# Posit-rounded convolution, two residual convolution pairs and a learned position bias

A Trainium2 kernel in raw Bass, and a series of changes to it. Each change is traced through the code, then its result is given.

Each image is folded into 4 by 2 pixel blocks so that 16 channels fill 128 partitions, and it is streamed in units of six block rows, 22 steps to a trip and six tail steps. In every step of a trip PE runs convs 4, 3, 2, 1 and 0 on units that lag by `LAG`, each into one of four PSUM pairs of two banks. ACT and DVE evacuate the pairs, round the input of conv 0 to posit values and split the other activations into `hi` and `lo`, while SP and ACT copy them shifted into the edge buffers `eq`, `elo` and `ehi`. Pool masks the padding and duplicates one row of each edge buffer for the neighbouring unit. Before the loop a small network fills `bias3`; counting semaphores, many of them with initial credits, order the engines.

## The inputs

The reference program's inputs, by name, type and shape:

~~~text
x: float32 [32, 16, 256, 256]
L0_conv_W: float32 [16, 16, 3, 3]
L0_conv_b: float32 [16]
L1_conv_w1: float32 [16, 16, 3, 3]
L1_conv_b1: float32 [16]
L1_conv_w2: float32 [16, 16, 3, 3]
L1_conv_b2: float32 [16]
L2_conv_w1: float32 [16, 16, 3, 3]
L2_conv_b1: float32 [16]
L2_conv_w2: float32 [16, 16, 3, 3]
L2_conv_b2: float32 [16]
L3_conv_W1: float32 [1, 32]
L3_conv_b1: float32 [32]
L3_conv_W2: float32 [32, 16]
L3_conv_b2: float32 [16]
L3_conv_c: float32 []
L3_conv_L_multiplier: float32 []
L3_conv_init_L: float32 []
~~~

## The kernel

This version passes the check below.

~~~python
from contextlib import ExitStack
import numpy as np
import concourse.bass as bass
from concourse import mybir
ALU = mybir.AluOpType
ACT = mybir.ActivationFunctionType
F32 = mybir.dt.float32
F32R = mybir.dt.float32r
BF16 = mybir.dt.bfloat16
U16 = mybir.dt.uint16
I32 = mybir.dt.int32
P = 128
IMAGES, CH, SIDE = 32, 16, 256
BR, BC = 4, 2
HB, WB = SIDE // BR, SIDE // BC
PITCH = WB + 2
ROWS = HB + 2
UR = 6
UN = UR * PITCH
SLOT = UN + 2
UPI = ROWS // UR
BODY = 2 * UPI
TRIPS = IMAGES // 2
UNITS = IMAGES * UPI
SHIFT = [1, 1, -1, 1, -1]
LAG = [0, 2, 3, 5, 6]
AHEAD = 2
LOADED = AHEAD + 1
STEPS = UNITS + LAG[4]
NCONV = 5
PS0, PSW = 4, 170
LN_EPS = 1e-6
RING8 = list(range(7)) * 2 + list(range(8))
EROWS = 2 * UR + 1
ACT_ORDER = ["P0", "F3", "P1", "S3hef", "P2", "S2e", "F1", "S2f", "S1hef", "F0", "S0ef"]
DVE_ORDER = ["R", "P0", "S3l", "F2", "S2hl", "P1", "P2", "S1l", "P3", "S0hl"]
POOL_ORDER = ["h2", "l2", "M3", "h3", "h1", "l3", "l1", "M2", "Q", "h0", "l0", "M1", "M0"]
PAIRS = [[0, 1, 2, 3, 0], [1, 2, 3, 1, 2]]
def active(l, s):
    return s - LAG[l] < UNITS
def bank_uses(step):
    return [(l, PAIRS[step % 2][4 - l]) for l in (4, 3, 2, 1, 0)]
def previous_use(k, l, tail):
    uses = [(j, m, p) for j in (k - 2, k - 1, k) for m, p in bank_uses(j)
            if not (tail and not active(m, UNITS + j))]
    at = [i for i, (j, m, _) in enumerate(uses) if (j, m) == (k, l)][0]
    for j, m, p in reversed(uses[:at]):
        if p == uses[at][2]:
            return m, k - j
    raise AssertionError
def build_program(nc, x, w0, ws, biases, consts, mlp, scalars, out):
    with ExitStack() as ctx:
        def sb(name, shape, dt):
            return ctx.enter_context(nc.sbuf_tensor(name, shape, dt))
        def sem(name):
            return ctx.enter_context(nc.semaphore(name))
        psum = ctx.enter_context(nc.psum_tensor("psum", [P, 4, 1024], F32))
        x_in = sb("x_in", [P, UN], F32)
        q = sb("q", [P, 2, UN], BF16)
        eq = sb("eq", [P, EROWS * PITCH], BF16)
        t02 = sb("t02", [P, max(RING8) + 1, UN], F32)
        t = [t02, sb("t1", [P, 1, UN], F32), t02, sb("t3", [P, 1, UN], F32)]
        hi = [sb(f"hi{l}", [P, 2, SLOT], F32R) for l in range(4)]
        lo = [sb(f"lo{l}", [P, 2, SLOT], F32R) for l in range(4)]
        ehi = [sb(f"ehi{l}", [P, EROWS * PITCH], F32R) for l in range(4)]
        elo = [sb(f"elo{l}", [P, EROWS * PITCH], F32R) for l in range(4)]
        o = sb("o", [P, UR * WB], F32)
        bias3 = sb("bias3", [P, HB, WB], F32)
        wq = sb("wq", [P, 3, P], BF16)
        wh = [None] + [sb(f"wh{l}", [P, 3, P], F32R) for l in range(1, NCONV)]
        wl = [None] + [sb(f"wl{l}", [P, 3, P], F32R) for l in range(1, NCONV)]
        b = sb("b", [P, NCONV], F32)
        cst = sb("cst", [P, consts.shape[1]], F32)
        zeros = sb("zeros", [P, PITCH], F32)
        scratch = sb("scratch", [P, 4, 1], F32)
        spare = sb("spare", [P, 9], F32)
        mag = sb("mag", [P, UN], F32)
        big = sb("big", [P, UN], F32)
        sgn = sb("sgn", [P, UN], BF16)
        exps = sb("exps", [P, UN], U16)
        half = sb("half", [P, UN], U16)
        rnd = sb("rnd", [P, UN], BF16)
        ml = sb("ml", [P, 3], F32)
        wm = sb("wm", [P, 2, P], F32)
        scl = sb("scl", [P, 3], F32)
        norm = sb("norm", [P, 4, HB], F32)
        absc = sb("absc", [P, 2], F32)
        ramp = big[:, 0:4 * WB].bitcast(I32)
        rel = [mag[:, 0:4 * WB], t[1][:, 0, 0:4 * WB]]
        hid = [o[:, 0:4 * WB], t[3][:, 0, 0:4 * WB]]
        consts_landed = sem("consts_landed")
        x_landed = sem("x_landed")
        mag_ready = sem("mag_ready")
        sgn_ready = sem("sgn_ready")
        clipped = sem("clipped")
        exps_ready = sem("exps_ready")
        half_ready = sem("half_ready")
        dist_ready = sem("dist_ready")
        prec_ready = sem("prec_ready")
        big_ready = sem("big_ready")
        tot_ready = sem("tot_ready")
        rnd_ready = sem("rnd_ready")
        q_ready = sem("q_ready")
        conv_done = [sem(f"conv_done{l}") for l in range(NCONV)]
        read_out = [sem(f"read_out{l}") for l in range(NCONV)]
        weights_split = sem("weights_split")
        hi_ready = [sem(f"hi_ready{l}") for l in range(4)]
        lo_ready = [sem(f"lo_ready{l}") for l in range(4)]
        ehi_ready = [sem(f"ehi_ready{l}") for l in range(4)]
        elo_landed = [sem(f"elo_landed{l}") for l in range(4)]
        ehi_twice = [sem(f"ehi_twice{l}") for l in range(4)]
        elo_twice = [sem(f"elo_twice{l}") for l in range(4)]
        eq_twice = sem("eq_twice")
        eq_landed = sem("eq_landed")
        masked = [sem(f"masked{l}") for l in range(4)]
        edge_done = [sem(f"edge_done{l}") for l in range(4)]
        out_ready = sem("out_ready")
        out_stored = sem("out_stored")
        norm_step = sem("norm_step")
        ln_step = sem("ln_step")
        ramp_ready = sem("ramp_ready")
        rel_ready = sem("rel_ready")
        log_ready = sem("log_ready")
        dist_norm = sem("dist_norm")
        hid_ready = sem("hid_ready")
        bias_mm = sem("bias_mm")
        bias_ready = sem("bias_ready")
        NCONST = 16 * (5 + NCONV)
        CHUNKS = HB // 4
        def slot(l, unit):
            return RING8[unit % BODY] if l in (0, 2) else 0
        def raw(l, count):
            return bias3[:].rearrange("p r w -> p (r w)")[:, 3 * P * l:3 * P * l + count * P]
        def ps_rows(pair):
            return psum[:, pair, PS0:PS0 + UR * PSW].rearrange("p (r w) -> p r w", w=PSW)
        def t_rows(l, unit, c0, c1):
            return t[l][:, slot(l, unit), 0:UN].rearrange("p (r w) -> p r w", w=PITCH)[:, :, c0:c1]
        o_rows = o[:].rearrange("p (r w) -> p r w", w=WB)
        def cols(l):
            return (1, 1 + WB) if SHIFT[l] == -1 or l == 0 else (0, 1 + WB)
        CREDIT = 2
        def masks(l, k):
            if l in (1, 3):
                return k + 1
            return sum((j - LAG[l]) % UPI in (0, UPI - 1) for j in range(k + 1))
        def edges(l, k):
            return sum((j - LAG[l]) % UPI in (0, UPI - 1) for j in range(k + 1))
        block = ctx.enter_context(nc.Block())
        def drive(engine, step, before=None, tail=True):
            if before:
                before()
            with engine.Fori(0, TRIPS) as trip:
                for k in range(BODY):
                    step(trip, k, False)
            if tail:
                for k in range(LAG[4]):
                    step(TRIPS, k, True)
        def runs(l, k, tail):
            return not tail or active(l, UNITS + k)
        def edge_at(unit, shift):
            return UR * (unit % 2) * PITCH + (0 if shift == 1 else PITCH)
        def edge_copies(src, dst, unit, shift):
            at = edge_at(unit, shift)
            if shift == 1:
                return [(dst[0:64, at:at + UN], src[0:64, 0:UN]), (dst[64:128, at:at + UN - 1], src[0:64, 1:UN])]
            return [(dst[64:128, at:at + UN], src[64:128, 0:UN]), (dst[0:64, at + 1:at + UN], src[64:128, 0:UN - 1])]
        def twice(unit, shift):
            return unit % 2 == (0 if shift == 1 else 1)
        def twices(l, k):
            return sum(twice(j - LAG[l], SHIFT[l + 1]) for j in range(k + 1))
        @block.sync
        def _(sp):
            def load(v0, v):
                if v >= 1:
                    sp.wait_ge(sgn_ready, v0 + v + 1)
                    sp.wait_ge(mag_ready, v0 + v + 1)
                sp.dma_start(x_in[:], x[bass.ds(v0 + v, 1), :, :].rearrange("a p n -> (a p) n")
                             ).then_inc(x_landed, 16)
            def edges_of(src, dst, unit, shift, landed):
                for d, x_ in edge_copies(src, dst, unit, shift):
                    sp.dma_start(d, x_).then_inc(landed, 16)
            load(0, 0)
            sp.dma_start(raw(0, 3), w0).then_inc(consts_landed, 16)
            for dst, src in ((cst, consts), (b, biases), (ml, mlp[:, 0:3]), (scl, scalars)):
                sp.dma_start(dst[:], src).then_inc(consts_landed, 16)
            sp.dma_start(wm[:].rearrange("p a m -> p (a m)"), mlp[:, 3:]).then_inc(consts_landed, 16)
            for l in range(1, NCONV):
                sp.dma_start(raw(l, 3), ws[l - 1]).then_inc(consts_landed, 16)
            for v in range(1, LOADED):
                load(0, v)
            sp.wait_ge(eq_landed, 16 * CREDIT)
            for v in range(AHEAD):
                sp.wait_ge(q_ready, v + 2)
                edges_of(q[:, v % 2, :], eq, v, SHIFT[0], eq_landed)
            def step(trip, k, tail):
                sp.wait_ge(out_ready, trip * BODY + k + 1)
                sp.dma_start(out[bass.ds(trip * BODY + k, 1), :, :].rearrange("a p n -> (a p) n"), o[:]
                             ).then_inc(out_stored, 16)
                if not tail:
                    load(trip * BODY, k + LOADED)
                for l in (3, 2, 1, 0):
                    if l == 0 and not tail:
                        sp.wait_ge(q_ready, trip * BODY + k + AHEAD + 2)
                        edges_of(q[:, (k + AHEAD) % 2, :], eq, k + AHEAD, SHIFT[0], eq_landed)
                    if runs(l, k, tail):
                        unit, s = k - LAG[l], SHIFT[l + 1]
                        done = trip * BODY + k + 1 + CREDIT
                        sp.wait_ge(lo_ready[l], done)
                        edges_of(lo[l][:, unit % 2, :].bitcast(F32), elo[l][:].bitcast(F32), unit, s, elo_landed[l])
            drive(sp, step)
            sp.wait_ge(out_stored, 16 * (STEPS + CREDIT))
        def reads_of(l):
            if l == 0:
                return [(q, False, wq[:, dx, :], dx) for dx in (0, 1)] + [(eq, True, wq[:, 2, :], 0)]
            hi_, lo_, ehi_, elo_ = hi[l - 1], lo[l - 1], ehi[l - 1], elo[l - 1]
            return [(hi_, False, w[l][:, dx, :], dx) for dx in (0, 1) for w in (wh, wl)] + [
                (ehi_, True, wh[l][:, 2, :], 0), (ehi_, True, wl[l][:, 2, :], 0),
                (lo_, False, wh[l][:, 0, :], 0), (lo_, False, wh[l][:, 1, :], 1), (elo_, True, wh[l][:, 2, :], 0)]
        @block.tensor
        def _(pe):
            pe.wait_ge(consts_landed, NCONST)
            for c in range(CHUNKS):
                for h in range(2):
                    pe.wait_ge(hid_ready, 2 * c + h + 1)
                    if h == 0 and c >= 2:
                        pe.wait_ge(bias_ready, c - 1)
                    mm = pe.matmul(psum[:, c % 2, 0:4 * WB], wm[:, h, :], hid[h],
                                   start=(h == 0), stop=(h == 1))
                    mm.then_inc(bias_mm, 1)
            pe.wait_ge(bias_ready, CHUNKS)
            pe.wait_ge(weights_split, 2 * (NCONV - 1))
            def step(trip, k, tail):
                for l in (4, 3, 2, 1, 0):
                    if not runs(l, k, tail):
                        continue
                    pair = PAIRS[k % 2][4 - l]
                    m, ago = previous_use(k, l, tail)
                    pe.wait_ge(read_out[m], trip * BODY + k + 1 - ago + CREDIT)
                    unit = k - LAG[l]
                    s = SHIFT[l]
                    if l == 0:
                        pe.wait_ge(q_ready, trip * BODY + k + 2 + 1)
                    c0 = cols(l)[0]
                    width = WB if l == 0 or s == -1 else PITCH
                    rows = ps_rows(pair)
                    reads = reads_of(l)
                    newest = min(k, LAG[l - 1]) if tail else k
                    this = min(k - 1, LAG[l - 1]) if s == 1 and tail else k - 1 if s == 1 else k
                    order = [(i, bank) for i in range(len(reads)) for bank in range(2)]
                    if s == 1:
                        order.sort(key=lambda ib: reads[ib[0]][1] + (reads[ib[0]][1] and ib[1]))
                    for i, bank in order:
                        src, edge, wt, dx = reads[i]
                        if src is eq:
                            pe.wait_ge(eq_landed, trip * (BODY * 32) + 32 * (k + AHEAD) + 16 * CREDIT)
                            pe.wait_ge(eq_twice, trip * (BODY // 2) + (k + AHEAD + 1) // 2)
                        elif edge:
                            n = newest if s == 1 and bank == 1 else this
                            twice_n = twices(l - 1, (n if s == 1 else n - 1) - 1) + twice(-1 - LAG[l - 1], s)
                            if src is ehi[l - 1]:
                                pe.wait_ge(ehi_ready[l - 1], trip * (BODY * 2) + 2 * (n + CREDIT))
                                pe.wait_ge(ehi_twice[l - 1], trip * (BODY // 2) + twice_n + CREDIT)
                            else:
                                pe.wait_ge(elo_landed[l - 1], trip * (BODY * 32) + 16 * (2 * n + CREDIT))
                                pe.wait_ge(elo_twice[l - 1], trip * (BODY // 2) + twice_n + CREDIT)
                        elif l:
                            pe.wait_ge((hi_ready if src is hi[l - 1] else lo_ready)[l - 1], trip * BODY + this + CREDIT)
                        if True:
                            if edge:
                                off = edge_at(unit, s) + (3 * bank + s) * PITCH + c0
                                place = src
                            else:
                                place, off = src[:, unit % 2, :], 3 * bank * PITCH + c0 + s * dx
                            if off + 3 * PITCH <= place.shape[1]:
                                rhs = place[:, off:off + 3 * PITCH].rearrange("p (r w) -> p r w", w=PITCH)[
                                    :, :, 0:width]
                            else:
                                in_row = off % PITCH
                                rhs = place[:, off - in_row:off - in_row + 3 * PITCH].rearrange(
                                    "p (r w) -> p r w", w=PITCH)[:, :, in_row:in_row + width]
                            mm = pe.matmul(rows[:, 3 * bank:3 * bank + 3, 0:width], wt, rhs,
                                           start=(i == 0), stop=(i == len(reads) - 1))
                    mm.then_inc(conv_done[l], 1)
            drive(pe, step)
        def split(engine, copy, l, trip, k, parts):
            unit = k - LAG[l]
            src = t[l][:, slot(l, unit), :]
            low = lo[l][:, unit % 2, 0:UN]
            done = trip * BODY + k + 1 + CREDIT
            for n, part in enumerate(parts):
                if part in "l":
                    engine.wait_ge(hi_ready[l], done)
                elif n == 0:
                    engine.wait_ge(read_out[l], done)
                    engine.wait_ge(masked[l], trip * masks(l, BODY - 1) + masks(l, k) + CREDIT)
                if part == "h":
                    copy(hi[l][:, unit % 2, 0:UN], src).then_inc(hi_ready[l], 1)
                elif part in "ef":
                    d, x_ = edge_copies(src, ehi[l], unit, SHIFT[l + 1])["ef".index(part)]
                    copy(d, x_).then_inc(ehi_ready[l], 1)
                else:
                    engine.tensor_tensor(low, src, hi[l][:, unit % 2, 0:UN].bitcast(F32), ALU.subtract
                                         ).then_inc(lo_ready[l], 1)
        @block.scalar
        def _(act):
            def posit(v0, v, part):
                done = v0 + v + 1
                src, n = x_in[:], UN
                if part == 0:
                    act.wait_ge(x_landed, v0 * 16 + 16 * (v + 1))
                    act.wait_ge(q_ready, done)
                    act.activation(mag[:, 0:n], src, ACT.Abs, scale=2.0).then_inc(mag_ready, 1)
                elif part == 1:
                    act.activation(sgn[:, 0:n], src, ACT.Sign).then_inc(sgn_ready, 1)
                else:
                    act.wait_ge(half_ready, done + 1)
                    act.activation(half[:, 0:n], half[:, 0:n], ACT.Abs, bias=cst[:, C_MID:C_MID + 1]
                                   ).then_inc(dist_ready, 1)
            def before():
                act.wait_ge(consts_landed, NCONST)
                n = 3 * P
                act.activation(sgn[:, 0:n], raw(0, 3), ACT.Sign).then_inc(sgn_ready, 1)
                act.activation(mag[:, 0:n], raw(0, 3), ACT.Abs, scale=2.0).then_inc(mag_ready, 1)
                act.wait_ge(half_ready, 1)
                act.activation(half[:, 0:n], half[:, 0:n], ACT.Abs, bias=cst[:, C_MID:C_MID + 1]
                               ).then_inc(dist_ready, 1)
                for v in range(AHEAD):
                    for part in range(3):
                        posit(0, v, part)
                act.activation(absc[:, 0:1], scl[:, 0:1], ACT.Abs).then_inc(ln_step, 1)
                act.activation(absc[:, 1:2], scl[:, 1:2], ACT.Abs, scale=scl[:, 2:3]).then_inc(ln_step, 1)
                act.wait_ge(norm_step, 1)
                act.wait_ge(ln_step, 2)
                act.activation(norm[:, 1, :], norm[:, 0, :], ACT.Ln, scale=absc[:, 0:1], bias=cst[:, C_ONE:C_ONE + 1]
                               ).then_inc(ln_step, 1)
                for c in range(CHUNKS):
                    for h in range(2):
                        i = 2 * c + h
                        act.wait_ge(rel_ready, i + 1)
                        act.activation(rel[h], rel[h], ACT.Ln, scale=absc[:, 0:1],
                                       bias=cst[:, C_ONE:C_ONE + 1]).then_inc(log_ready, 1)
                        act.wait_ge(dist_norm, i + 1)
                        if i >= 2:
                            act.wait_ge(bias_mm, i - 1)
                        act.activation(hid[h], rel[h], ACT.Relu, scale=ml[:, 0:1], bias=ml[:, 1:2]
                                       ).then_inc(hid_ready, 1)
            def evacuate(l, trip, k):
                unit = k - LAG[l]
                c0, c1 = cols(l)
                act.wait_ge(conv_done[l], trip * BODY + k + 1)
                if l == 0:
                    act.wait_ge(read_out[4], trip * BODY + k + CREDIT)
                src = ps_rows(PAIRS[k % 2][4 - l])[:, :, 0:c1 - c0]
                act.activation(t_rows(l, unit, c0, c1), src, ACT.Identity if l == 0 else ACT.Relu,
                               bias=b[:, l:l + 1], scale=0.25 if l == 0 else 1.0).then_inc(read_out[l], 1)
            def copy(dst, src):
                return act.activation(dst, src, ACT.Copy)
            def step(trip, k, tail):
                for task in ACT_ORDER:
                    kind, n = task[0], int(task[1])
                    if kind == "P":
                        if not tail:
                            posit(trip * BODY, k + AHEAD, n)
                    elif runs(n, k, tail):
                        if kind == "F":
                            evacuate(n, trip, k)
                        else:
                            split(act, copy, n, trip, k, task[2:])
            drive(act, step, before)
        @block.vector
        def _(dve):
            def posit(n, dst, done):
                for part in range(4):
                    posit_part(part, n, dst, done)
            def posit_part(part, n, dst, done, step=None):
                if part == 3:
                    posit_round(n, dst, done, step)
                else:
                    (posit_exponent, posit_precision, posit_add)[part](n, dst, done)
            def posit_exponent(n, dst, done):
                dve.wait_ge(mag_ready, done + 1)
                dve.tensor_scalar(mag[:, 0:n], mag[:, 0:n], 2.0 ** -11, 2.0 ** 13, ALU.max, ALU.min
                                  ).then_inc(clipped, 1)
                dve.wait_ge(clipped, done + 1)
                high = mag[:].bitcast(U16).rearrange("p (n e) -> p n e", e=2)[:, 0:n, 1]
                dve.tensor_scalar(exps[:, 0:n], high, 0x7F80, None, ALU.bitwise_and).then_inc(exps_ready, 1)
                dve.wait_ge(exps_ready, done + 1)
                dve.tensor_scalar(half[:, 0:n], exps[:, 0:n], 1, 0x3F80, ALU.logical_shift_right,
                                  ALU.bitwise_and).then_inc(half_ready, 1)
            def posit_precision(n, dst, done):
                dve.wait_ge(dist_ready, done + 1)
                dve.tensor_scalar(half[:, 0:n], half[:, 0:n], 145.5 * 128, 150.0 * 128, ALU.add, ALU.min
                                  ).then_inc(prec_ready, 1)
                dve.wait_ge(prec_ready, done + 1)
                dve.scalar_tensor_tensor(big[:, 0:n], half[:, 0:n].bitcast(BF16), 1.0, exps[:, 0:n].bitcast(BF16),
                                         ALU.add, ALU.mult).then_inc(big_ready, 1)
            def posit_add(n, dst, done):
                dve.wait_ge(big_ready, done + 1)
                dve.tensor_tensor(mag[:, 0:n], mag[:, 0:n], big[:, 0:n], ALU.add).then_inc(tot_ready, 1)
            def posit_round(n, dst, done, step=None):
                dve.wait_ge(tot_ready, done + 1)
                dve.tensor_tensor(rnd[:, 0:n], mag[:, 0:n], big[:, 0:n], ALU.subtract).then_inc(rnd_ready, 1)
                dve.wait_ge(rnd_ready, done + 1)
                dve.wait_ge(sgn_ready, done + 1)
                if step is not None:
                    dve.wait_ge(conv_done[0], step + 1)
                dve.tensor_tensor(dst, rnd[:, 0:n], sgn[:, 0:n], ALU.mult).then_inc(q_ready, 1)
            def before():
                dve.wait_ge(consts_landed, NCONST)
                posit(3 * P, wq[:].rearrange("p a m -> p (a m)"), 0)
                for v in range(AHEAD):
                    posit(UN, q[:, v % 2, :], v + 1)
                for l in range(1, NCONV):
                    both = raw(l, 3).rearrange("p (a m) -> p a m", m=P)
                    dve.tensor_copy(wh[l][:], both).then_inc(weights_split, 1)
                    dve.wait_ge(weights_split, 2 * l - 1)
                    dve.tensor_tensor(wl[l][:], both[:, 0:3, :], wh[l][:, 0:3, :].bitcast(F32), ALU.subtract
                                      ).then_inc(weights_split, 1)
                dve.memset(eq[:], 0.0).then_inc(eq_landed, 16 * CREDIT)
                dve.wait_ge(ln_step, 2)
                dve.tensor_scalar(norm[:, 0, :], cst[:, C_ROW:C_ROW + HB], absc[:, 1:2], None, ALU.max
                                  ).then_inc(norm_step, 1)
                dve.wait_ge(ln_step, 3)
                dve.tensor_scalar(norm[:, 2, :], norm[:, 1, :], LN_EPS, None, ALU.add).then_inc(norm_step, 1)
                dve.wait_ge(norm_step, 2)
                dve.reciprocal(norm[:, 3, :], norm[:, 2, :]).then_inc(norm_step, 1)
                dve.wait_ge(norm_step, 3)
                dve.wait_ge(ramp_ready, 1)
                def distance(c):
                    for h in range(2):
                        if c >= 1:
                            dve.wait_ge(hid_ready, 2 * (c - 1) + h + 1)
                        base = cst[:, C_REL + 2 * c + h:C_REL + 2 * c + h + 1]
                        dve.tensor_scalar(rel[h], ramp, base, 0.0, ALU.add, ALU.max
                                          ).then_inc(rel_ready, 1)
                        dve.wait_ge(log_ready, 2 * c + h + 1)
                        for r in range(4):
                            m = dve.tensor_scalar(rel[h][:, r * WB:(r + 1) * WB], rel[h][:, r * WB:(r + 1) * WB],
                                                  norm[:, 3, 4 * c + r:4 * c + r + 1], None, ALU.mult)
                        m.then_inc(dist_norm, 1)
                for c in range(CHUNKS):
                    distance(c)
                    dve.wait_ge(bias_mm, 2 * c + 2)
                    dve.tensor_scalar(bias3[:, 4 * c:4 * c + 4, :], psum[:, c % 2, 0:4 * WB].rearrange(
                        "p (r w) -> p r w", w=WB), ml[:, 2:3], None, ALU.add).then_inc(bias_ready, 1)
                dve.wait_ge(bias_ready, CHUNKS)
                for l in range(4):
                    if l != 2:
                        dve.memset(t[l][:], 0.0).then_inc(read_out[l], CREDIT)
                    dve.memset(hi[l][:].bitcast(F32), 0.0).then_inc(hi_ready[l], CREDIT)
                    dve.memset(lo[l][:].bitcast(F32), 0.0).then_inc(lo_ready[l], CREDIT)
                    dve.memset(ehi[l][:].bitcast(F32), 0.0).then_inc(ehi_ready[l], 2 * CREDIT)
                    dve.memset(elo[l][:].bitcast(F32), 0.0).then_inc(elo_landed[l], 16 * CREDIT)
                    dve.memset(spare[:, l:l + 1], 0.0).then_inc(ehi_twice[l], CREDIT)
                    dve.memset(spare[:, 5 + l:6 + l], 0.0).then_inc(elo_twice[l], CREDIT)
                dve.memset(spare[:, 4:5], 0.0).then_inc(read_out[2], CREDIT)
                dve.memset(zeros[:], 0.0).then_inc(read_out[4], CREDIT)
                dve.memset(o[:], 0.0).then_inc(out_stored, 16 * CREDIT)
                for l in range(NCONV):
                    dve.wait_ge(read_out[l], CREDIT)
                for l in range(4):
                    dve.wait_ge(hi_ready[l], CREDIT)
                    dve.wait_ge(lo_ready[l], CREDIT)
                    dve.wait_ge(ehi_ready[l], 2 * CREDIT)
                dve.wait_ge(weights_split, 2 * (NCONV - 1))
                dve.wait_ge(out_stored, 16 * CREDIT)
                dve.wait_ge(bias_ready, CHUNKS)
            def residual(trip, k):
                unit = k - LAG[2]
                dve.wait_ge(conv_done[2], trip * BODY + k + 1)
                dve.scalar_tensor_tensor(t_rows(2, unit, 1, 1 + WB), ps_rows(PAIRS[k % 2][2])[:, :, 0:WB],
                                         b[:, 2:3], t_rows(0, unit, 1, 1 + WB), ALU.add, ALU.add
                                         ).then_inc(read_out[2], 1)
            def result(trip, k):
                unit = k - LAG[4]
                dve.wait_ge(conv_done[4], trip * BODY + k + 1)
                dve.wait_ge(out_stored, trip * (BODY * 16) + 16 * (k + CREDIT))
                dve.scalar_tensor_tensor(o_rows, ps_rows(PAIRS[k % 2][0])[:, :, 0:WB], b[:, 4:5],
                                         t_rows(2, unit, 1, 1 + WB), ALU.add, ALU.add).then_inc(read_out[4], 1)
                ui = unit % UPI
                r0, r1 = (1 if ui == 0 else 0), (UR - 1 if ui == UPI - 1 else UR)
                g = UR * ui - 1
                dve.wait_ge(read_out[4], trip * BODY + k + 1 + CREDIT)
                dve.tensor_tensor(o_rows[:, r0:r1, :], o_rows[:, r0:r1, :], bias3[:, g + r0:g + r1, :],
                                  ALU.add).then_inc(out_ready, 1)
            def copy(dst, src):
                return dve.tensor_copy(dst, src)
            def step(trip, k, tail):
                where, done = q[:, (k + AHEAD) % 2, :], trip * BODY + k + AHEAD + 1
                for task in DVE_ORDER:
                    kind, n = task[0], int((task + "0")[1])
                    if kind == "R":
                        result(trip, k)
                    elif kind == "P":
                        if not tail:
                            posit_part(n, UN, where, done, trip * BODY + k)
                    elif runs(n, k, tail):
                        if kind == "F":
                            residual(trip, k)
                        else:
                            split(dve, copy, n, trip, k, task[2:])
            drive(dve, step, before)
        @block.gpsimd
        def _(pool):
            def before():
                pool.wait_ge(q_ready, AHEAD + 1)
                pool.iota(ramp, pattern=[[BR, 4], [-BC, WB]], base=0, channel_multiplier=0).then_inc(ramp_ready, 1)
                pool.wait_ge(consts_landed, NCONST)
                pool.wait_ge(read_out[4], CREDIT)
                for l in range(4):
                    pool.wait_ge(read_out[l], CREDIT)
                    pool.tensor_tensor(scratch[:, l, :], zeros[:, 0:1], zeros[:, 0:1], ALU.mult).then_inc(masked[l], CREDIT)
                pool.wait_ge(eq_landed, 16 * (2 * AHEAD + CREDIT))
                for v in range(0, AHEAD, 2):
                    row_twice(eq, v, SHIFT[0]).then_inc(eq_twice, 1)
            def mask(l, trip, k):
                    unit = k - LAG[l]
                    ui = unit % UPI
                    rows = t_rows(l, unit, 0, PITCH)
                    if l in (0, 2):
                        if ui in (0, UPI - 1):
                            r = 0 if ui == 0 else UR - 1
                            pool.wait_ge(read_out[l], trip * BODY + k + 1 + CREDIT)
                            pool.tensor_tensor(rows[:, r, :], zeros[:], zeros[:], ALU.mult).then_inc(masked[l], 1)
                    else:
                        pool.wait_ge(read_out[l], trip * BODY + k + 1 + CREDIT)
                        edge = rows[:, :, 0:WB + 1:WB]
                        mask = cst[:, C_EDGE:C_EDGE + 2 * UR].rearrange("p (r e) -> p r e", e=2)
                        first = pool.tensor_tensor(edge, edge, mask, ALU.mult)
                        if ui == 0:
                            first.then_inc(edge_done[l], 1)
                            pool.wait_ge(edge_done[l], trip * 4 + edges(l, k))
                            pool.tensor_tensor(rows[:, 0, :], rows[:, 0, :], cst[:, C_TOP:C_TOP + PITCH], ALU.mult).then_inc(masked[l], 1)
                        elif ui == UPI - 1:
                            first.then_inc(edge_done[l], 1)
                            pool.wait_ge(edge_done[l], trip * 4 + edges(l, k))
                            pool.tensor_tensor(rows[:, UR - 2, :], rows[:, UR - 2, :], cst[:, C_BOTTOM:C_BOTTOM + PITCH],
                                               ALU.mult).then_inc(masked[l], 1)
                        else:
                            first.then_inc(masked[l], 1)
            def row_twice(src, unit, shift):
                at, to = (0, 2 * UR) if shift == 1 else (2 * UR, 0)
                row = src[:, at * PITCH:(at + 1) * PITCH]
                other = src[:, to * PITCH:(to + 1) * PITCH]
                if src is eq:
                    return pool.tensor_tensor(other, row, zeros[:].bitcast(BF16)[:, 0:PITCH], ALU.add)
                return pool.tensor_tensor(other, row.bitcast(F32), zeros[:], ALU.add)
            def twice_hi(l, trip, k):
                if twice(k - LAG[l], SHIFT[l + 1]):
                    pool.wait_ge(ehi_ready[l], trip * (2 * BODY) + 2 * (k + 1 + CREDIT))
                    row_twice(ehi[l], k - LAG[l], SHIFT[l + 1]).then_inc(ehi_twice[l], 1)
            def twice_lo(l, trip, k):
                if twice(k - LAG[l], SHIFT[l + 1]):
                    pool.wait_ge(elo_landed[l], trip * (32 * BODY) + 16 * (2 * (k + 1) + CREDIT))
                    row_twice(elo[l], k - LAG[l], SHIFT[l + 1]).then_inc(elo_twice[l], 1)
            def twice_q(trip, v):
                if twice(v, SHIFT[0]):
                    pool.wait_ge(eq_landed, trip * (32 * BODY) + 16 * (2 * (v + 1) + CREDIT))
                    row_twice(eq, v, SHIFT[0]).then_inc(eq_twice, 1)
            def step(trip, k, tail):
                for task in POOL_ORDER:
                    kind, l = task[0], int((task + "0")[1])
                    if kind == "Q":
                        if not tail:
                            twice_q(trip, k - 1 + AHEAD)
                    elif kind == "M":
                        if runs(l, k, tail):
                            mask(l, trip, k)
                    elif runs(l, k - 1, tail):
                        {"h": twice_hi, "l": twice_lo}[kind](l, trip, k - 1)
            drive(pool, step, before)
C_MID, C_ONE, C_EDGE = 0, 1, 2
C_ROW = C_EDGE + 2 * UR
C_REL = C_ROW + HB
C_TOP = C_REL + 2 * (HB // 4)
C_BOTTOM = C_TOP + PITCH
C_END = C_BOTTOM + PITCH
def constants():
    c = np.zeros((P, C_END), np.float32)
    c[:, C_MID] = -63.5 * 128
    c[:, C_ONE] = 1.0
    p = np.arange(P)
    r, par = p // 32, p % 32 // 16
    for row in range(UR):
        c[:, C_EDGE + 2 * row] = par == 1
        c[:, C_EDGE + 2 * row + 1] = par == 0
    for g in range(HB):
        c[:, C_ROW + g] = BR * g + r
    c[:, C_TOP:C_TOP + PITCH] = (r == 3)[:, None]
    c[:, C_BOTTOM:C_BOTTOM + PITCH] = (r < 3)[:, None]
    for n in range(HB // 4):
        for h in range(2):
            c[:, C_REL + 2 * n + h] = 16 * n + r - h
    return c
def banded(w, shift):
    m = np.zeros((4, P, P), w.dtype)
    base = 0 if shift == 1 else 2
    for read in range(4):
        dy, dx = shift * (read // 2), shift * (read % 2)
        for r in range(BR):
            for c in range(BC):
                for r2 in range(BR):
                    for c2 in range(BC):
                        ky = BR * dy + r - r2 + base
                        kx = BC * dx + c - c2 + base
                        if 0 <= ky < 3 and 0 <= kx < 3:
                            i, j = (r * BC + c) * CH, (r2 * BC + c2) * CH
                            m[read, i:i + CH, j:j + CH] = w[:, :, ky, kx].T
    return m
def with_edges(m, shift):
    e = np.zeros_like(m[0])
    if shift == 1:
        e[0:64], e[64:128] = m[2][0:64], m[3][0:64]
    else:
        e[64:128], e[0:64] = m[2][64:128], m[3][64:128]
    return np.stack([m[0], m[1], e])
def flat(m):
    return np.ascontiguousarray(m.transpose(1, 0, 2)).reshape(P, -1)
def kernel(**inputs):
    import concourse.bacc as bacc
    from concourse.bass_utils import run_bass_kernel_spmd
    a = {n: np.ascontiguousarray(v) for n, v in inputs.items()}
    f = np.float32
    x = a["x"]
    padded = np.zeros((IMAGES, CH, BR * (ROWS - 1), BC * (PITCH - 1)), x.dtype)
    padded[:, :, 1:1 + SIDE, 1:1 + SIDE] = x
    blocks = padded.reshape(IMAGES, CH, ROWS - 1, BR, PITCH - 1, BC).transpose(3, 5, 1, 0, 2, 4)
    stream = np.zeros((P, IMAGES, ROWS, PITCH), x.dtype)
    stream[:, :, 1:, 1:] = blocks.reshape(P, IMAGES, ROWS - 1, PITCH - 1)
    xs = np.zeros((UNITS + LOADED, P, UN), x.dtype)
    xs[:UNITS] = stream.reshape(P, UNITS, UN).transpose(1, 0, 2)
    names = ["L0_conv_b", "L1_conv_b1", "L1_conv_b2", "L2_conv_b1", "L2_conv_b2"]
    biases = np.stack([np.tile(a[n], BR * BC) for n in names], axis=1)
    weights = ["L0_conv_W", "L1_conv_w1", "L1_conv_w2", "L2_conv_w1", "L2_conv_w2"]
    wb = [banded(a[n], s) for n, s in zip(weights, SHIFT)]
    wb = [flat(with_edges(m, s)) for m, s in zip(wb, SHIFT)]
    hidden = a["L3_conv_W1"].shape[1]
    mlp = np.zeros((P, 3 + 2 * P), x.dtype)
    mlp[:, 0] = np.tile(a["L3_conv_W1"][0], BR)
    mlp[:, 1] = np.tile(a["L3_conv_b1"], BR)
    mlp[:, 2] = np.tile(a["L3_conv_b2"], BR * BC)
    for h in range(2):
        for r in range(BR):
            at = 3 + h * P + (r * BC + h) * CH
            mlp[r * hidden:(r + 1) * hidden, at:at + CH] = a["L3_conv_W2"]
    scalars = np.stack([np.broadcast_to(a[n], (P,)) for n in
                        ("L3_conv_c", "L3_conv_L_multiplier", "L3_conv_init_L")], axis=1)
    arrays = {"in_x": xs, "in_w0": wb[0], "in_b": np.ascontiguousarray(biases), "in_const": constants(),
              "in_mlp": mlp, "in_scalars": np.ascontiguousarray(scalars)}
    for l in range(1, NCONV):
        arrays[f"in_w{l}"] = wb[l]
    nc = bacc.Bacc("TRN2", target_bir_lowering=False, num_devices=1)
    aps = {n: nc.dram_tensor(n, v.shape, mybir.dt.from_np(v.dtype), kind="ExternalInput").ap()
           for n, v in arrays.items()}
    out = nc.dram_tensor("out", (STEPS, P, UR * WB), F32, kind="ExternalOutput").ap()
    build_program(nc, aps["in_x"], aps["in_w0"], [aps[f"in_w{l}"] for l in range(1, NCONV)], aps["in_b"],
                  aps["in_const"], aps["in_mlp"], aps["in_scalars"], out)
    got = run_bass_kernel_spmd(nc, [arrays], core_ids=[0]).results[0]["out"]
    y = got[LAG[4]:].reshape(IMAGES, UPI, P, UR, WB).transpose(0, 2, 1, 3, 4).reshape(IMAGES, P, ROWS, WB)
    y = y[:, :, 1:1 + HB, :].reshape(IMAGES, BR, BC, CH, HB, WB).transpose(0, 3, 4, 1, 5, 2)
    return np.ascontiguousarray(y).reshape(IMAGES, CH, SIDE, SIDE)
~~~

## The check

Each version is built for the chip and then run in the instruction-level simulator with its race detector on. The run must end, and the outputs must be finite and agree with the reference within bounds. A version can fail by a data race (a PSUM bank conflict among them), a semaphore race, a deadlock, NaN or inf, wrong values, a read of memory that it has not written, or a refusal by the build. The simulator fills memory that was never written with NaN and refuses most reads of bytes that still belong to an earlier tile.

## Change 1, to the kernel above

~~~diff
--- before.py
+++ after.py
@@ -33,8 +33,8 @@
 RING8 = list(range(7)) * 2 + list(range(8))
 EROWS = 2 * UR + 1
 ACT_ORDER = ["P0", "F3", "P1", "S3hef", "P2", "S2e", "F1", "S2f", "S1hef", "F0", "S0ef"]
-DVE_ORDER = ["R", "P0", "S3l", "F2", "S2hl", "P1", "P2", "S1l", "P3", "S0hl"]
-POOL_ORDER = ["h2", "l2", "M3", "h3", "h1", "l3", "l1", "M2", "Q", "h0", "l0", "M1", "M0"]
+DVE_ORDER = ["R", "P0", "S3l", "F2", "S2hl", "P1", "P2", "S1l", "S0hl"]
+POOL_ORDER = ["M3", "h3", "h2", "h1", "h0", "M2", "l3", "l2", "l1", "l0", "M1", "Q", "M0"]
 PAIRS = [[0, 1, 2, 3, 0], [1, 2, 3, 1, 2]]
 def active(l, s):
     return s - LAG[l] < UNITS
@@ -199,7 +199,7 @@
                 if not tail:
                     load(trip * BODY, k + LOADED)
                 for l in (3, 2, 1, 0):
-                    if l == 0 and not tail:
+                    if l == 1 and not tail:
                         sp.wait_ge(q_ready, trip * BODY + k + AHEAD + 2)
                         edges_of(q[:, (k + AHEAD) % 2, :], eq, k + AHEAD, SHIFT[0], eq_landed)
                     if runs(l, k, tail):
@@ -370,13 +370,13 @@
         @block.vector
         def _(dve):
             def posit(n, dst, done):
-                for part in range(4):
+                for part in range(3):
                     posit_part(part, n, dst, done)
             def posit_part(part, n, dst, done, step=None):
-                if part == 3:
+                if part == 2:
                     posit_round(n, dst, done, step)
                 else:
-                    (posit_exponent, posit_precision, posit_add)[part](n, dst, done)
+                    (posit_exponent, posit_precision)[part](n, dst, done)
             def posit_exponent(n, dst, done):
                 dve.wait_ge(mag_ready, done + 1)
                 dve.tensor_scalar(mag[:, 0:n], mag[:, 0:n], 2.0 ** -11, 2.0 ** 13, ALU.max, ALU.min
@@ -394,10 +394,9 @@
                 dve.wait_ge(prec_ready, done + 1)
                 dve.scalar_tensor_tensor(big[:, 0:n], half[:, 0:n].bitcast(BF16), 1.0, exps[:, 0:n].bitcast(BF16),
                                          ALU.add, ALU.mult).then_inc(big_ready, 1)
-            def posit_add(n, dst, done):
+            def posit_round(n, dst, done, step=None):
                 dve.wait_ge(big_ready, done + 1)
                 dve.tensor_tensor(mag[:, 0:n], mag[:, 0:n], big[:, 0:n], ALU.add).then_inc(tot_ready, 1)
-            def posit_round(n, dst, done, step=None):
                 dve.wait_ge(tot_ready, done + 1)
                 dve.tensor_tensor(rnd[:, 0:n], mag[:, 0:n], big[:, 0:n], ALU.subtract).then_inc(rnd_ready, 1)
                 dve.wait_ge(rnd_ready, done + 1)
@@ -562,7 +561,7 @@
                     kind, l = task[0], int((task + "0")[1])
                     if kind == "Q":
                         if not tail:
-                            twice_q(trip, k - 1 + AHEAD)
+                            twice_q(trip, k + AHEAD)
                     elif kind == "M":
                         if runs(l, k, tail):
                             mask(l, trip, k)
~~~

The change folds `posit_add` into `posit_round`, reorders Pool's tasks so that `M3` comes first, sends the `eq` copies before layer 1's `elo` copies, and duplicates the `eq` row one step earlier. Two things are to be checked: whether the `ehi_twice[2]` and `elo_twice[2]` counts that conv 3 needs never depend on `M3`'s `read_out[3]` wait, and whether `Q`'s `eq_landed` wait can be met before `M0`.

At step 0 conv 3 reads `ehi[2]` with `s` = 1. Its first edge matmul has `n` = -1, so `twices` gives 0 and `twice(-1 - LAG[l - 1], s)` is `twice(-4, 1)`, which is 1. PE waits for `ehi_twice[2]` >= 0 + 1 + 2 = 3. DVE's `spare` memset supplies 2. The third count is Pool's `h2` of step 0, which handles unit -4; `l2` is the same for `elo_twice[2]`. Both now stand behind `M3`, which waits for `read_out[3]` >= 3 against a credit of 2.

At step 0 `Q` waits for `eq_landed` >= 128: 32 of credit, 64 for units 0 and 1, 32 for unit 2. SP sends unit 2 after `out_ready`, `load`'s waits on `sgn_ready` and `mag_ready`, `lo_ready[3]`, `lo_ready[2]` and `q_ready` >= 4, none of which needs `M0`. That wait adds no circle.

The missing `read_out[3]` count is ACT's `F3`, which waits for `conv_done[3]` >= 1. That increment sits on conv 3's last matmul, behind PE's wait for 3. Pool waits for ACT, ACT for PE, and PE for `h2` behind `M3`, so step 0 never ends.

Verdict: it deadlocks.

Result: the version deadlocked.

~~~text
DeadlockException: Deadlock detected!
simulate(): machine quiescent with 12 timeline(s) still parked — deadlock:
  Core 0: PE waits for PL, PL waits for ACT, ACT waits for PE.
  The program has branches, so an instruction said to be still to come may never run.
  Core 0: PE is stuck at I-974 (Matmult, kernel.py:281): ehi_twice2 (Sem142) is 2 and must be >= 3. PL I-8340 (TensorTensor, kernel.py:546) would add 1, but comes 2 instructions after I-8334, where PL is stuck; 12 more instructions would add to it.
  Core 0: PL is stuck at I-8334 (TensorTensor, kernel.py:528): read_out3 (Sem121) is 2 and must be >= 3. ACT I-5997 (Activation, kernel.py:354) would add 1, but ACT is stuck at it; 26 more instructions would add to it.
  Core 0: ACT is stuck at I-5997 (Activation, kernel.py:354): conv_done3 (Sem116) is 0
~~~

## Change 2, to the kernel above

~~~diff
--- before.py
+++ after.py
@@ -166,6 +166,14 @@
             return [(dst[64:128, at:at + UN], src[64:128, 0:UN]), (dst[0:64, at + 1:at + UN], src[64:128, 0:UN - 1])]
         def twice(unit, shift):
             return unit % 2 == (0 if shift == 1 else 1)
+        def row_copies(src, dst, shift):
+            if shift == 1:
+                at = 2 * UR * PITCH
+                return [(dst[0:64, at:at + PITCH], src[0:64, 0:PITCH]),
+                        (dst[64:128, at:at + PITCH - 1], src[0:64, 1:PITCH])]
+            at = (UR - 1) * PITCH
+            return [(dst[64:128, 0:PITCH], src[64:128, at:at + PITCH]),
+                    (dst[0:64, 1:PITCH], src[64:128, at:at + PITCH - 1])]
         def twices(l, k):
             return sum(twice(j - LAG[l], SHIFT[l + 1]) for j in range(k + 1))
         @block.sync
@@ -179,6 +187,9 @@
             def edges_of(src, dst, unit, shift, landed):
                 for d, x_ in edge_copies(src, dst, unit, shift):
                     sp.dma_start(d, x_).then_inc(landed, 16)
+                if twice(unit, shift):
+                    for d, x_ in row_copies(src, dst, shift):
+                        sp.dma_start(d, x_).then_inc(landed, 16)
             load(0, 0)
             sp.dma_start(raw(0, 3), w0).then_inc(consts_landed, 16)
             for dst, src in ((cst, consts), (b, biases), (ml, mlp[:, 0:3]), (scl, scalars)):
~~~

The change adds `row_copies`, two further DMAs that `edges_of` issues for every unit for which `twice` holds, each raising the same `landed` semaphore by 16. Two things are to be checked: whether each wait on `eq_landed` and `elo_landed` is met only once the copies it stands for have landed, and whether the row that `row_copies` writes is ordered against Pool's `row_twice` on that row.

The memset of `eq` gives `eq_landed` 32. For unit 0 `twice(0, 1)` holds, so `edges_of` now issues four DMAs, worth 64; unit 1 issues two, worth 32. SP starts unit 1 after only `q_ready` >= 3, so all six can be in flight. Pool's `before` still waits for `16 * (2 * AHEAD + CREDIT)` = 96, which is any four of the six. Unit 0's four meet it with unit 1 still moving; the two row copies and unit 1's two meet it with unit 0's block copies outstanding. The Trainium skill's page "DMA: Bandwidth & Descriptors" says that nothing orders DMAs across the 16 engines. `row_twice` then reads row 0, which those block copies write. The `elo_landed` waits also assume 32 per unit, while every second unit adds 64.

For shift 1 `row_copies` writes row 12, at `2 * UR * PITCH`, and `row_twice` has `to` = `2 * UR`, the same row. Only that `eq_landed` wait stands between them, and it can pass with the row copies outstanding. This second fault lies behind the ambiguous wait, which is met first.

Verdict: it fails with a semaphore race.

Result: the version failed with a semaphore race.

~~~text
SemaphoreRace: Pool (I-8445) waits for semaphore $149 eq_landed >= 96, which can be met by SP (I-71) (incremented it to 48), SP (I-72) (incremented it to 64), SP (I-73) (incremented it to 80), SP (I-74) (incremented it to 96) and also by SP (I-73) (incremented it to 80), SP (I-74) (incremented it to 96), SP (I-76) (incremented it to 112), SP (I-77) (incremented it to 128): on hardware the wait may pass after either.
~~~

## Change 3, to the kernel above

~~~diff
--- before.py
+++ after.py
@@ -335,10 +335,11 @@
                                ).then_inc(ln_step, 1)
                 for c in range(CHUNKS):
                     for h in range(2):
-                        i = 2 * c + h
-                        act.wait_ge(rel_ready, i + 1)
+                        act.wait_ge(rel_ready, 2 * c + h + 1)
                         act.activation(rel[h], rel[h], ACT.Ln, scale=absc[:, 0:1],
                                        bias=cst[:, C_ONE:C_ONE + 1]).then_inc(log_ready, 1)
+                    for h in range(2):
+                        i = 2 * c + h
                         act.wait_ge(dist_norm, i + 1)
                         if i >= 2:
                             act.wait_ge(bias_mm, i - 1)
@@ -426,42 +427,46 @@
                 dve.reciprocal(norm[:, 3, :], norm[:, 2, :]).then_inc(norm_step, 1)
                 dve.wait_ge(norm_step, 3)
                 dve.wait_ge(ramp_ready, 1)
-                def distance(c):
+                def distances(c):
                     for h in range(2):
                         if c >= 1:
                             dve.wait_ge(hid_ready, 2 * (c - 1) + h + 1)
                         base = cst[:, C_REL + 2 * c + h:C_REL + 2 * c + h + 1]
-                        dve.tensor_scalar(rel[h], ramp, base, 0.0, ALU.add, ALU.max
-                                          ).then_inc(rel_ready, 1)
+                        dve.tensor_scalar(rel[h], ramp, base, 0.0, ALU.add, ALU.max).then_inc(rel_ready, 1)
+                def normalize(c):
+                    for h in range(2):
                         dve.wait_ge(log_ready, 2 * c + h + 1)
                         for r in range(4):
                             m = dve.tensor_scalar(rel[h][:, r * WB:(r + 1) * WB], rel[h][:, r * WB:(r + 1) * WB],
                                                   norm[:, 3, 4 * c + r:4 * c + r + 1], None, ALU.mult)
                         m.then_inc(dist_norm, 1)
-                for c in range(CHUNKS):
-                    distance(c)
+                def add_b2(c):
                     dve.wait_ge(bias_mm, 2 * c + 2)
                     dve.tensor_scalar(bias3[:, 4 * c:4 * c + 4, :], psum[:, c % 2, 0:4 * WB].rearrange(
                         "p (r w) -> p r w", w=WB), ml[:, 2:3], None, ALU.add).then_inc(bias_ready, 1)
+                for c in range(CHUNKS):
+                    distances(c)
+                    if c >= 1:
+                        add_b2(c - 1)
+                    normalize(c)
+                add_b2(CHUNKS - 1)
                 dve.wait_ge(bias_ready, CHUNKS)
                 for l in range(4):
-                    if l != 2:
+                    if l in (1, 3):
                         dve.memset(t[l][:], 0.0).then_inc(read_out[l], CREDIT)
-                    dve.memset(hi[l][:].bitcast(F32), 0.0).then_inc(hi_ready[l], CREDIT)
-                    dve.memset(lo[l][:].bitcast(F32), 0.0).then_inc(lo_ready[l], CREDIT)
-                    dve.memset(ehi[l][:].bitcast(F32), 0.0).then_inc(ehi_ready[l], 2 * CREDIT)
-                    dve.memset(elo[l][:].bitcast(F32), 0.0).then_inc(elo_landed[l], 16 * CREDIT)
                     dve.memset(spare[:, l:l + 1], 0.0).then_inc(ehi_twice[l], CREDIT)
                     dve.memset(spare[:, 5 + l:6 + l], 0.0).then_inc(elo_twice[l], CREDIT)
                 dve.memset(spare[:, 4:5], 0.0).then_inc(read_out[2], CREDIT)
-                dve.memset(zeros[:], 0.0).then_inc(read_out[4], CREDIT)
                 dve.memset(o[:], 0.0).then_inc(out_stored, 16 * CREDIT)
-                for l in range(NCONV):
-                    dve.wait_ge(read_out[l], CREDIT)
+                dve.wait_ge(read_out[0], CREDIT)
                 for l in range(4):
+                    dve.wait_ge(elo_landed[l], 16 * CREDIT)
                     dve.wait_ge(hi_ready[l], CREDIT)
                     dve.wait_ge(lo_ready[l], CREDIT)
                     dve.wait_ge(ehi_ready[l], 2 * CREDIT)
+                dve.memset(zeros[:], 0.0).then_inc(read_out[4], CREDIT)
+                for l in range(NCONV):
+                    dve.wait_ge(read_out[l], CREDIT)
                 dve.wait_ge(weights_split, 2 * (NCONV - 1))
                 dve.wait_ge(out_stored, 16 * CREDIT)
                 dve.wait_ge(bias_ready, CHUNKS)
@@ -505,6 +510,12 @@
             def before():
                 pool.wait_ge(q_ready, AHEAD + 1)
                 pool.iota(ramp, pattern=[[BR, 4], [-BC, WB]], base=0, channel_multiplier=0).then_inc(ramp_ready, 1)
+                pool.memset(t02[:], 0.0).then_inc(read_out[0], CREDIT)
+                for l in range(4):
+                    pool.memset(hi[l][:].bitcast(F32), 0.0).then_inc(hi_ready[l], CREDIT)
+                    pool.memset(lo[l][:].bitcast(F32), 0.0).then_inc(lo_ready[l], CREDIT)
+                    pool.memset(ehi[l][:].bitcast(F32), 0.0).then_inc(ehi_ready[l], 2 * CREDIT)
+                    pool.memset(elo[l][:].bitcast(F32), 0.0).then_inc(elo_landed[l], 16 * CREDIT)
                 pool.wait_ge(consts_landed, NCONST)
                 pool.wait_ge(read_out[4], CREDIT)
                 for l in range(4):
~~~

The change splits the bias loop into `distances`, `normalize` and `add_b2`, overlapping chunks, and moves the clearing of `t02`, `hi`, `lo`, `ehi` and `elo` to Pool. Two things are to be checked: whether every first use of those buffers is ordered after Pool's memsets, and whether the new order of waits among DVE, ACT and PE is free of cycles and reuses `rel`, `hid` and `psum` safely.

Pool's memset of `t02` raises `read_out[0]`, and those of `hi`, `lo`, `ehi` and `elo` raise their own semaphores. DVE waits for all of them before the `zeros` memset raises `read_out[4]`, which `F0` and Pool's first masked counts need. PE waits on the operand counts. First uses follow the clearing.

Inside the loop `distances(c)` waits for chunk c - 1's `hid_ready` before rewriting `rel`, each Relu waits for `bias_mm` >= i - 1 before rewriting `hid`, and PE waits for `bias_ready` >= c - 1 before reusing `psum`. Every wait names earlier work, so no circle forms.

The loop's exit remains. `rel[0]` is `mag`, and ACT's last four instructions in `before` are now Ln 30, Ln 31, Relu 30, Relu 31. ACT's last proof about itself is `dist_norm` >= 32, which follows `log_ready` >= 32, hence Ln 31. Relu 30, which reads `mag`, comes after Ln 31. `P0` of step 0 then writes `mag` on `x_landed` >= 48 and `q_ready` >= 3, both independent of Relu 30. "ScalarE: Activation LUTs" in the Trainium skill says back-to-back ACTIVATEs overlap, so the write is unordered against the read.

Verdict: it fails with a data race.

Result: the version failed with a data race.

~~~text
RaceCondition: Single-core race (core 0)
WRITE(mag) without proper synchronization with prior op READ(mag) which is Activation instruction #75, but this WRITE is only synchronized with Activation instructions through #74.
Prior Instruction I-5974 : ACT Activation wait:S[bias_mm]>=29 out=[dt.float32@o_set:[[768, 128], [1, 512]]] in=[dt.float32@mag_set:[[780, 128], [1, 512]], dt.float32@ml_set+1:[[3, 128], [1, 1]], dt.float32@ml_set:[[3, 128], [1, 1]], 0] func=ActivationFunctionType.Relu  update:S[hid_ready]++1
Current Instruction I-5993 : ACT Activation wait:S[q_ready]>=R[Activation_tmp_5990] out=[dt.float32@mag_set:[[780, 128], [1, 780]]] in=[dt.float32@x_in_set:[[780, 128], [1, 780]], 0, 2, 0] func=ActivationFunctionType.Abs  update:S[mag_ready]++1
~~~

## Change 4, to the kernel above

~~~diff
--- before.py
+++ after.py
@@ -212,10 +212,10 @@
         def reads_of(l):
             if l == 0:
                 return [(q, False, wq[:, dx, :], dx) for dx in (0, 1)] + [(eq, True, wq[:, 2, :], 0)]
-            hi_, lo_, ehi_, elo_ = hi[l - 1], lo[l - 1], ehi[l - 1], elo[l - 1]
-            return [(hi_, False, w[l][:, dx, :], dx) for dx in (0, 1) for w in (wh, wl)] + [
-                (ehi_, True, wh[l][:, 2, :], 0), (ehi_, True, wl[l][:, 2, :], 0),
-                (lo_, False, wh[l][:, 0, :], 0), (lo_, False, wh[l][:, 1, :], 1), (elo_, True, wh[l][:, 2, :], 0)]
+            reads = [(t_, False, w[l][:, dx, :], dx) for dx in (0, 1)
+                     for t_, w in ((hi[l - 1], wh), (hi[l - 1], wl), (lo[l - 1], wh))]
+            return reads + [(ehi[l - 1], True, wh[l][:, 2, :], 0), (ehi[l - 1], True, wl[l][:, 2, :], 0),
+                            (elo[l - 1], True, wh[l][:, 2, :], 0)]
         @block.tensor
         def _(pe):
             pe.wait_ge(consts_landed, NCONST)
@@ -235,7 +235,8 @@
                         continue
                     pair = PAIRS[k % 2][4 - l]
                     m, ago = previous_use(k, l, tail)
-                    pe.wait_ge(read_out[m], trip * BODY + k + 1 - ago + CREDIT)
+                    if ago < 2:
+                        pe.wait_ge(read_out[m], trip * BODY + k + 1 - ago + CREDIT)
                     unit = k - LAG[l]
                     s = SHIFT[l]
                     if l == 0:
~~~

The change moves the `lo` reads ahead of the edge reads in `reads_of`, and makes PE skip the `read_out` wait when a pair's previous use lies two steps back. Two things are to be checked: whether PE's remaining waits imply that this earlier use was read out, in the tail too, and whether each bank's matmuls still begin with `start`, end with `stop` and follow their operands' waits.

In the body only conv 4 of an even step has `ago` = 2: pair 0 was last used by conv 0 at step k - 2. At step k - 1 conv 1's bank 1 edge read waits for `ehi_ready[0]`; at step 1 that is 2 * (1 + 2) = 6, the credit of 4 plus step 0's `S0ef`. `S0ef` itself waited for `read_out[0]` >= 3, which is `F0` of step 0. Before the first step PE waits for `bias_ready` >= `CHUNKS`.

In the tail `ago` is 2 for conv 4 at k = 0, 2 and 4. The body's last step covers k = 0 in the same way. For k = 2, conv 1 at k = 1 waits for `read_out[4]` of that later step. For k = 4, conv 3 at k = 3 waits for `read_out[2]` of step 2, and DVE issues that `F2` only after its own `read_out[4]` wait in `result`.

For convs 1 to 4 `reads_of` still lists nine reads, six plain and then three edge. Both orders keep `i` rising within a bank, so read 0 starts and read 8 stops each group. `src is hi[l - 1]` still picks `hi_ready` or `lo_ready`. Only the last matmul signals, so moving waits within a conv closes no circle.

Verdict: it passes the check.

Result: the version passed the check.

## Change 5, to the kernel above

~~~diff
--- before.py
+++ after.py
@@ -335,15 +335,17 @@
                                ).then_inc(ln_step, 1)
                 for c in range(CHUNKS):
                     for h in range(2):
-                        i = 2 * c + h
-                        act.wait_ge(rel_ready, i + 1)
+                        act.wait_ge(rel_ready, 2 * c + h + 1)
                         act.activation(rel[h], rel[h], ACT.Ln, scale=absc[:, 0:1],
                                        bias=cst[:, C_ONE:C_ONE + 1]).then_inc(log_ready, 1)
+                    for h in range(2):
+                        i = 2 * c + h
                         act.wait_ge(dist_norm, i + 1)
                         if i >= 2:
                             act.wait_ge(bias_mm, i - 1)
                         act.activation(hid[h], rel[h], ACT.Relu, scale=ml[:, 0:1], bias=ml[:, 1:2]
                                        ).then_inc(hid_ready, 1)
+                act.wait_ge(hid_ready, 2 * CHUNKS)
             def evacuate(l, trip, k):
                 unit = k - LAG[l]
                 c0, c1 = cols(l)
@@ -426,31 +428,33 @@
                 dve.reciprocal(norm[:, 3, :], norm[:, 2, :]).then_inc(norm_step, 1)
                 dve.wait_ge(norm_step, 3)
                 dve.wait_ge(ramp_ready, 1)
-                def distance(c):
+                def distances(c):
                     for h in range(2):
                         if c >= 1:
                             dve.wait_ge(hid_ready, 2 * (c - 1) + h + 1)
                         base = cst[:, C_REL + 2 * c + h:C_REL + 2 * c + h + 1]
-                        dve.tensor_scalar(rel[h], ramp, base, 0.0, ALU.add, ALU.max
-                                          ).then_inc(rel_ready, 1)
+                        dve.tensor_scalar(rel[h], ramp, base, 0.0, ALU.add, ALU.max).then_inc(rel_ready, 1)
+                def normalize(c):
+                    for h in range(2):
                         dve.wait_ge(log_ready, 2 * c + h + 1)
                         for r in range(4):
                             m = dve.tensor_scalar(rel[h][:, r * WB:(r + 1) * WB], rel[h][:, r * WB:(r + 1) * WB],
                                                   norm[:, 3, 4 * c + r:4 * c + r + 1], None, ALU.mult)
                         m.then_inc(dist_norm, 1)
-                for c in range(CHUNKS):
-                    distance(c)
+                def add_b2(c):
                     dve.wait_ge(bias_mm, 2 * c + 2)
                     dve.tensor_scalar(bias3[:, 4 * c:4 * c + 4, :], psum[:, c % 2, 0:4 * WB].rearrange(
                         "p (r w) -> p r w", w=WB), ml[:, 2:3], None, ALU.add).then_inc(bias_ready, 1)
+                for c in range(CHUNKS):
+                    distances(c)
+                    if c >= 1:
+                        add_b2(c - 1)
+                    normalize(c)
+                add_b2(CHUNKS - 1)
                 dve.wait_ge(bias_ready, CHUNKS)
                 for l in range(4):
-                    if l != 2:
+                    if l in (1, 3):
                         dve.memset(t[l][:], 0.0).then_inc(read_out[l], CREDIT)
-                    dve.memset(hi[l][:].bitcast(F32), 0.0).then_inc(hi_ready[l], CREDIT)
-                    dve.memset(lo[l][:].bitcast(F32), 0.0).then_inc(lo_ready[l], CREDIT)
-                    dve.memset(ehi[l][:].bitcast(F32), 0.0).then_inc(ehi_ready[l], 2 * CREDIT)
-                    dve.memset(elo[l][:].bitcast(F32), 0.0).then_inc(elo_landed[l], 16 * CREDIT)
                     dve.memset(spare[:, l:l + 1], 0.0).then_inc(ehi_twice[l], CREDIT)
                     dve.memset(spare[:, 5 + l:6 + l], 0.0).then_inc(elo_twice[l], CREDIT)
                 dve.memset(spare[:, 4:5], 0.0).then_inc(read_out[2], CREDIT)
@@ -462,6 +466,9 @@
                     dve.wait_ge(hi_ready[l], CREDIT)
                     dve.wait_ge(lo_ready[l], CREDIT)
                     dve.wait_ge(ehi_ready[l], 2 * CREDIT)
+                dve.memset(zeros[:], 0.0).then_inc(read_out[4], CREDIT)
+                for l in range(NCONV):
+                    dve.wait_ge(read_out[l], CREDIT)
                 dve.wait_ge(weights_split, 2 * (NCONV - 1))
                 dve.wait_ge(out_stored, 16 * CREDIT)
                 dve.wait_ge(bias_ready, CHUNKS)
@@ -505,6 +512,12 @@
             def before():
                 pool.wait_ge(q_ready, AHEAD + 1)
                 pool.iota(ramp, pattern=[[BR, 4], [-BC, WB]], base=0, channel_multiplier=0).then_inc(ramp_ready, 1)
+                pool.memset(t02[:], 0.0).then_inc(read_out[0], CREDIT)
+                for l in range(4):
+                    pool.memset(hi[l][:].bitcast(F32), 0.0).then_inc(hi_ready[l], CREDIT)
+                    pool.memset(lo[l][:].bitcast(F32), 0.0).then_inc(lo_ready[l], CREDIT)
+                    pool.memset(ehi[l][:].bitcast(F32), 0.0).then_inc(ehi_ready[l], 2 * CREDIT)
+                    pool.memset(elo[l][:].bitcast(F32), 0.0).then_inc(elo_landed[l], 16 * CREDIT)
                 pool.wait_ge(consts_landed, NCONST)
                 pool.wait_ge(read_out[4], CREDIT)
                 for l in range(4):
~~~

The change overlaps the bias chunks, moves the clearing of `t02`, `hi`, `lo`, `ehi` and `elo` to Pool, and adds a `zeros` memset and `read_out` waits late in DVE's `before`. Two things are to be checked: whether `read_out[4]` enters the steps at the count that its waits assume, and whether every write of `zeros` is complete before Pool reads it.

`dve.memset(zeros[:], 0.0).then_inc(read_out[4], CREDIT)` now stands twice in DVE's `before`, so `read_out[4]` enters step 0 at 4. There `result` waits for 3 to see its own first write of `o_rows`, and PE's conv 0, which reuses pair 0 after conv 4, also waits for 3. Both are met before `result` has read pair 0.

The first memset takes the count to 2, and Pool waits for just that. Its waits on `read_out[0]` to `read_out[3]` are met by its own `t02` memset and by DVE memsets ahead of the second `zeros` memset. Pool then runs four multiplies that read `zeros[:, 0:1]` and raise `masked[l]`. On the way to its second memset DVE waits on `read_out`, `hi_ready`, `lo_ready` and `ehi_ready`; the last Pool instruction these cover is the memset of `ehi[3]`, ahead of the four reads. DVE does not wait on `masked` anywhere in `before`.

The second write of `zeros` therefore races those reads. Both memsets store 0.0, so neither order of that write and those reads changes the value read; the surplus count would do harm, but `result` runs only after `before`.

Verdict: it fails with a data race.

Result: the version failed with a data race.

~~~text
RaceCondition: Single-core race (core 0)
WRITE(zeros) without proper synchronization with prior op READ(zeros) which is Pool instruction #27, but this WRITE is only synchronized with Pool instructions through #22.
Prior Instruction I-8328 :  PL TensorTensor out=[dt.float32@scratch_set+3:[[4, 128], [1, 1]]] in=[dt.float32@zeros_set:[[130, 128], [1, 1]], dt.float32@zeros_set:[[130, 128], [1, 1]]] op=AluOpType.mult  update:S[masked3]+=2
Current Instruction I-7249 : DVE Memset out=[dt.float32@zeros_set:[[130, 128], [1, 130]]] mode=Const constant=0  update:S[read_out4]+=2
~~~
